# A change to a kernel

A Trainium2 kernel in Tile. Each change is traced through the code before it is run; then its result is given, and at the end why.

## The inputs

From the reference program:

~~~python
kernel_name = 'mk_conv_seq_d4_conv_nchw128_f8d26d'
~~~

The reference program's inputs, by name, type and shape:

~~~text
x: float32 [2, 128, 64, 64]
L0_conv_gn_w: float32 [128]
L0_conv_gn_b: float32 [128]
L0_conv_w_qkv: float32 [384, 128]
L0_conv_b_qkv: float32 [384]
L0_conv_w_proj: float32 [128, 128]
L0_conv_b_proj: float32 [128]
L1_conv_cv1_w: float32 [64, 128, 3, 3]
L1_conv_cv1_g: float32 [64]
L1_conv_cv1_b: float32 [64]
L1_conv_conv0_w: float32 [128, 64, 9, 9]
L1_conv_conv0_g: float32 [128]
L1_conv_conv0_b: float32 [128]
L1_conv_offx_w: float32 [18, 64, 3, 3]
L1_conv_offx_b: float32 [18]
L1_conv_offx_g: float32 [18]
L1_conv_offx_beta: float32 [18]
L1_conv_dscx_w: float32 [128, 64, 9]
L1_conv_dscx_b: float32 [128]
L1_conv_gnx_g: float32 [128]
L1_conv_gnx_b: float32 [128]
L1_conv_offy_w: float32 [18, 64, 3, 3]
L1_conv_offy_b: float32 [18]
L1_conv_offy_g: float32 [18]
L1_conv_offy_beta: float32 [18]
L1_conv_dscy_w: float32 [128, 64, 9]
L1_conv_dscy_b: float32 [128]
L1_conv_gny_g: float32 [128]
L1_conv_gny_b: float32 [128]
L1_conv_fuse_w: float32 [128, 384, 1, 1]
L1_conv_fuse_g: float32 [128]
L1_conv_fuse_b: float32 [128]
L2_conv_w1: float32 [128, 128, 3, 3]
L2_conv_b1: float32 [128]
L2_conv_w2: float32 [128, 128, 3, 3]
L2_conv_b2: float32 [128]
L3_conv_ln_w: float32 [128]
L3_conv_ln_b: float32 [128]
L3_conv_W_in: float32 [512, 128]
L3_conv_conv_w: float32 [256, 1, 4]
L3_conv_conv_b: float32 [256]
L3_conv_W_xp: float32 [40, 256]
L3_conv_W_dt: float32 [256, 8]
L3_conv_b_dt: float32 [256]
L3_conv_A_log: float32 [256, 16]
L3_conv_Dp: float32 [256]
L3_conv_W_out: float32 [128, 256]
L3_conv_W_fuse: float32 [128, 512]
L3_conv_b_fuse: float32 [128]
~~~

## The kernel

This version passes the check below. Parts that the changes do not touch are left out, as marked.

~~~python
from contextlib import ExitStack
import numpy as np
import concourse.bass as bass
import concourse.tile as tile
from concourse import mybir
from concourse.masks import make_identity
from concourse._compat import with_exitstack
F32 = mybir.dt.float32
F16 = mybir.dt.float16
BF16 = mybir.dt.bfloat16
F32R = mybir.dt.float32r
I32 = mybir.dt.int32
# ... lines 13 to 16 left out
P = 128
NB = 2
HW = 64
L = HW * HW
BLK = 512
NBLK = L // BLK
RB = BLK // HW
NH = 4
CH = P // NH
K9 = 9
KC = K9 // 2
HP = HW + 2
H8 = HW + 2 * KC
N_STATE = 16
# ... lines 31 to 42 left out
def interior(g, b, r0=0, rows=HW):
    return g.xa[:, b, 1 + r0 : 1 + r0 + rows, 1 : 1 + HW]
def columns(g, b, w0, n):
    return g.xa[:, b, 1 : 1 + HW, 1 + w0 : 1 + w0 + n].rearrange("p h w -> p w h")
def img(t):
    return t.rearrange("p (r w) -> p r w", w=HW)
def vec(g, name):
    i = VI[name]
    return g.vecs[:, i : i + 1]
# ... lines 52 to 74 left out
def layer0(g, I):
    nc, tc = g.nc, g.tc
    with ExitStack() as ctx:
# ... lines 78 to 92 left out
        with ExitStack() as pctx:
            pw = pctx.enter_context(tc.tile_pool(name="l0pw", bufs=1))
# ... lines 95 to 115 left out
            def group_norm(b):
# ... lines 117 to 124 left out
                for k in range(NBLK):
                    xv = interior(g, b, k * RB, RB)
# ... lines 127 to 142 left out
            def values(b, k):
                pv = psg.tile([P, BLK], F32, name="pm")
                for r in range(RB):
                    half = slice(64 * (r % 2), 64 * (r % 2) + 64)
                    nc.tensor.matmul(
                        pv[half, r // 2 * P : (r // 2 + 1) * P], g.xa[:, b, 1 + k * RB + r, 1 : 1 + HW], wv,
# ... lines 149 to 151 left out
                nc.scalar.copy(v32.rearrange("p c h d -> p (c h d)"), pv)
                dst = v3[b][:, 4 * k : 4 * k + 4]
                nc.scalar.copy(dst[:, :, :, 0:CH], v32)
                nc.gpsimd.tensor_sub(v32, v32, dst[:, :, :, 0:CH])
                nc.scalar.copy(dst[:, :, :, CH : 2 * CH], v32)
                return lambda: nc.gpsimd.tensor_sub(dst[:, :, :, 2 * CH : 3 * CH], v32, dst[:, :, :, CH : 2 * CH])
            with tc.manual_schedule():
                for b in range(NB):
                    group_norm(b)
                due = []
                for b in range(NB):
                    for k in range(NBLK):
                        for j in range(2):
                            f = rotated(b, k, j)
                            for f0 in due:
                                f0()
                            due = [f]
                        due.append(values(b, k))
                    if b == 0:
                        load_head(g, qd, kd, q4, k4, 0)
                for f0 in due:
                    f0()
            t4 = pw.tile([P, NB, 2], F32, name="t4")
# ... lines 175 to 181 left out
            hn = pw.tile([1, NB, 2, NH], F32, name="hn")
            nc.vector.tensor_copy(hn.rearrange("p b j h -> p (b j h)"), pn[0:1, : NB * 2 * NH])
            pr = pw.tile([1, NB, NH], F32, name="pr")
            nc.vector.tensor_mul(pr, hn[:, :, 0, :], hn[:, :, 1, :])
            ok = pw.tile([1, NB, NH], F32, name="ok")
            nc.vector.tensor_scalar(ok, pr, 81.0, None, ALU.is_lt)
            okm = pw.tile([1, 1], F32, name="okm")
# ... lines 189 to 195 left out
def load_head(g, qd, kd, q4, k4, n):
    b, h = divmod(n, NH)
    rows = slice(h * CH, (h + 1) * CH)
    src = kd[b][rows, :].rearrange("p (j r m) -> p j r m", r=4, m=P)
    for r in range(4):
        g.nc.sync.dma_start(k4[n % 2][r * CH : (r + 1) * CH], src[:, :, r, :])
        g.nc.sync.dma_start(q4[n % 2][r * CH : (r + 1) * CH, :], qd[b][rows, :])
def attend(g, v3, wpt, bo, qd, kd, q4, k4):
    nc, tc = g.nc, g.tc
    NS = L // P
    GR = 2
    with ExitStack() as ctx:
# ... lines 208 to 213 left out
        def scores(group):
            ps = pss.tile([P, GR, BLK], F32, name="ps")
            for i, (b, h, qb, kb) in enumerate(group):
                rows = slice((kb % 4) * CH, (kb % 4 + 1) * CH)
                nc.tensor.matmul(
                    ps[:, i, :], k4[h % 2][rows, kb // 4, :], q4[h % 2][rows, qb * BLK : (qb + 1) * BLK],
# ... lines 220 to 226 left out
        def weigh(group, e):
            nonlocal acc
            for i, (b, h, qb, kb) in enumerate(group):
                if kb == 0:
                    acc = psa.tile([P, BLK], F32, name="acc")
                nc.tensor.matmul(acc, v3[b][:, kb, h, :], e[:, i, :], start=(kb == 0), stop=(kb == NS - 1))
                if kb == NS - 1:
                    normalise(b, h, qb, acc)
                    if h == NH - 1:
                        done.append((b, qb))
        def normalise(b, h, qb, acc):
# ... lines 238 to 244 left out
            for j in range(3):
                rows = slice(32 * j, 32 * j + 32)
                nc.vector.tensor_tensor(parts[:, j, :], acc[rows], rec[rows], ALU.mult)
# ... lines 248 to 251 left out
        def project(b, qb):
            pp = pss.tile([P, GR, BLK], F32, name="ps")
            nc.tensor.matmul(pp[:, 0, :], wpt, att[b][:, qb * BLK : (qb + 1) * BLK], start=True, stop=True)
            xv = interior(g, b, qb * RB, RB)
            nc.vector.scalar_tensor_tensor(xv, img(pp[:, 0, :]), bo, xv, ALU.add, ALU.add)
        units = [
            (b, h, qb, kb) for b in range(NB) for h in range(NH) for qb in range(NBLK) for kb in range(NS)
        ]
        held, done = [], []
        for u in range(0, len(units), 4):
            if done and u % NS == 4 * 7:
                project(*done.pop(0))
            for i in range(u, u + 4, GR):
                held.append((units[i : i + GR], scores(units[i : i + GR])))
            if len(held) > 8 // GR:
                for i in range(u, u + 4, GR):
                    weigh(*held.pop(0))
# ... lines 269 to 275 left out
def attend_any(g, v3, wp3, bo, qd, kd, q4):
    nc, tc = g.nc, g.tc
    NS = L // P
    with ExitStack() as ctx:
        big = ctx.enter_context(tc.tile_pool(name="l0big", bufs=1))
        sm = ctx.enter_context(tc.tile_pool(name="l0sm", bufs=2))
        at = ctx.enter_context(tc.tile_pool(name="l0at", bufs=2))
# ... lines 283 to 287 left out
        for b in range(NB):
# ... lines 289 to 291 left out
            def scores(qt, h):
                rows = slice(h * CH, (h + 1) * CH)
                s16 = at.tile([P, L], F16, name="s16")
                mx = sm.tile([P, 4], F32, name="mx")
                for j in range(4):
                    ps = pss.tile([P, 2, BLK], F32, name="ps")
                    for i in range(2):
                        k0 = (2 * j + i) * BLK
                        nc.tensor.matmul(
                            ps[:, i, :],
                            qr[rows, qt * P : (qt + 1) * P],
                            kr[rows, k0 : k0 + BLK],
# ... lines 304 to 306 left out
                    nc.vector.tensor_scalar(
                        s16[:, j * 2 * BLK : (j + 1) * 2 * BLK],
                        ps.rearrange("p a b -> p (a b)"),
                        1.0, None, ALU.mult, ALU.max, accum_out=mx[:, j : j + 1],
# ... lines 311 to 315 left out
                nc.vector.tensor_scalar(nm, nm16, 8.0, None, ALU.add)
                e16 = at.tile([P, L], F16, name="e16s")
                return s16, nm, e16
            for qt in range(NS):
                aT = sm.tile([96, NH, P], F32, name="aT")
                for h in range(NH):
                    s16, nm, e16 = scores(qt, h)
                    nc.scalar.activation(e16, s16, AF.Exp, bias=nm)
                    pt = at.tile([P, NS, P], F16, name="pt")
# ... lines 325 to 331 left out
                    for s in range(NS):
                        nc.tensor.matmul(po, v3[b][:, s, h, :], pt[:, s, :], start=(s == 0), stop=(s == NS - 1))
# ... lines 334 to 336 left out
                    nc.vector.tensor_tensor(aT[:, h, :], po[0:96], rec, ALU.mult)
# ... lines 338 to 340 left out
                xv = interior(g, b, qt * 2, 2)
                nc.vector.scalar_tensor_tensor(xv, img(pp), bo, xv, ALU.add, ALU.add)
# ... lines 343 to 364 left out
def stem_and_wide(g, I, hz, fw):
    nc, tc = g.nc, g.tc
    RP = 16
    NP = HW // 2
    NQ = K9 // 3
    CW = (H8 - 2) // 2
    with ExitStack() as ctx:
        a = ctx.enter_context(tc.tile_pool(name="l1a", bufs=1))
        wk = ctx.enter_context(tc.tile_pool(name="l1awk", bufs=2))
# ... lines 374 to 376 left out
        w0 = a.tile([P, K9, NQ, 3, P], F32, name="w0")
# ... lines 378 to 383 left out
        for b in range(NB):
            nc.sync.dma_start(g.xs[b].rearrange("c (h w) -> c h w", w=HW), interior(g, b))
        w1 = a.tile([P, K9, NQ, P], F32, name="w1")
# ... lines 387 to 390 left out
        def wide_weights(t0):
            g0, g1, g2 = (w0[:, t0 : t0 + 3, :, x, :] for x in range(3))
            u = w1[:, t0 : t0 + 3]
            nc.vector.tensor_add(u, g0, g2)
            nc.vector.tensor_add(u, u, g1)
            nc.vector.tensor_scalar(u, u, 0.5, None, ALU.mult)
            nc.vector.tensor_sub(g1, u, g1)
        def stem(k):
            r0 = k * RB
            pc = ps.tile([P, BLK], F32, name="m")
            for t in range(9):
                dy, dx = divmod(t, 3)
                for b in range(NB):
                    nc.tensor.matmul(
                        pc[64 * b : 64 * b + 64, :], cw[:, t, :],
                        g.xa[:, b, r0 + dy : r0 + dy + RB, dx : dx + HW],
                        start=(t == 0), stop=(t == 8),
                    )
            nc.scalar.activation(
                hz[:, KC + r0 : KC + r0 + RB, KC : KC + HW], img(pc), AF.Gelu,
                bias=vec(g, "cv1_b"), scale=vec(g, "cv1_g"),
            )
            rows = hz[:, KC + r0 : KC + r0 + RB, :]
            for p in range(2):
                d = [rows[:, :, p + x : p + x + 2 * CW - 1 : 2] for x in range(3)]
                o = [t[:, p, r0 : r0 + RB, :] for t in comb]
# ... lines 417 to 419 left out
        def product(m, x, b, k):
            half = slice(64 * b, 64 * b + 64)
            for dy in sorted(range(K9), key=lambda d: abs(d - KC)):
                i0, i1 = max(0, KC - dy - k * RP), min(RP, HW + KC - dy - k * RP)
                for q in range(NQ):
                    x0 = 3 * q + (x > 0)
                    r0 = k * RP + i0 + dy - KC
                    src = comb[(0, 1, 2, 0)[x]][half, x0 % 2, r0 : r0 + i1 - i0, x0 // 2 : x0 // 2 + NP]
                    w = w1[half, dy, q, :] if x == 1 else w0[half, dy, q, (0, 0, 1, 2)[x], :]
                    yield lambda m=m, w=w, src=src, i0=i0, i1=i1, f=(dy == KC and q == 0), l=(dy == 2 * KC and q == NQ - 1): (
                        nc.tensor.matmul(m[:, i0 * NP : i1 * NP], w, src, start=f, stop=l)
                    )
        def fuse(k, o):
            for b in range(NB):
                for h in range(2):
                    pf = ps.tile([P, BLK], F32, name="m")
                    nc.tensor.matmul(pf, fw[:, 0, :], flat(o[b][:, h * RB : (h + 1) * RB, :]), start=True, stop=True)
                    xv = interior(g, b, k * RP + h * RB, RB)
                    if h:
                        nc.scalar.copy(xv, img(pf))
                    else:
                        nc.vector.tensor_copy(xv, img(pf))
        with tc.manual_schedule():
# ... lines 443 to 447 left out
            for k in range(HW // RP):
                m, y, o = {}, {}, {}
                for n, x in enumerate((1, 2, 0, 3)):
# ... lines 451 to 455 left out
                    for b in range(NB):
                        if x == 1:
                            m1 = wk.tile([P, BLK], F32, name=f"m1{b}", bufs=1)
                            nc.scalar.copy(m1, m[1, b])
                            y[b] = [wk.tile([P, BLK], F32, name=f"y{i}{b}") for i in range(2)]
                            y[b].append(m1)
                        elif x == 2:
                            nc.vector.tensor_add(y[b][0], y[b][2], m[2, b])
                            nc.vector.tensor_sub(y[b][1], y[b][2], m[2, b])
                        else:
# ... lines 466 to 468 left out
                            if x == 0:
                                o[b] = wk.tile([P, RP, HW], F32, name=f"o{b}", bufs=1)
                            nc.scalar.activation(
                                o[b][:, :, i::2], y[b][i].rearrange("p (r i) -> p r i", i=NP), AF.Silu,
                                bias=vec(g, "conv0_b"), scale=vec(g, "conv0_g"),
# ... lines 474 to 477 left out
            fuse(HW // RP - 1, ready)
def offsets(g, I, hz, pos):
    nc, tc = g.nc, g.tc
    with ExitStack() as ctx:
# ... lines 482 to 495 left out
        nc.vector.scalar_tensor_tensor(ob, ov[:, 0:1], ov[:, 1:2], ov[:, 2:3], ALU.mult, ALU.add)
        yt = a.tile([64, L], F32, name="yt")
        def conv(k):
            pc = ps.tile([P, BLK], F32, name="pc")
            for t in range(9):
                dy, dx = divmod(t, 3)
                x0 = KC - 1 + dx
                for e in range(2):
                    y0 = (k + e) * RB + KC - 1 + dy
# ... lines 505 to 509 left out
        def place(k, pc):
            th = sm.tile([P, BLK], F32, name="th")
            nc.scalar.activation(th, pc, AF.Tanh, bias=ob, scale=ov[:, 0:1])
# ... lines 513 to 518 left out
            for e in range(2):
                r0 = (k + e) * RB
                for di in range(2):
                    out = img(yt[32 * di : 32 * di + 32])
                    if di == 0:
                        out = out.rearrange("p w h -> p h w")
                    src = img(y0[64 * e + 32 * di : 64 * e + 32 * di + 32])
                    eng = nc.gpsimd if e else nc.vector
                    eng.tensor_scalar(out[:, r0 : r0 + RB, :], src, 0.0, HW - 1.0, ALU.max, ALU.min)
# ... lines 528 to 537 left out
def snakes(g, ctx, hz, pos, dsc, dsw, grp, fw):
    nc, tc = g.nc, g.tc
    CN = 4
    NT = KC
# ... lines 542 to 547 left out
    wk = ctx.enter_context(tc.tile_pool(name="l1wk", bufs=4))
    psb = ctx.enter_context(tc.tile_pool(name="l1psb", bufs=2, space=PSUM))
# ... lines 550 to 569 left out
    def positions(di, m):
        if di > 1:
            return
        hats[di, m] = wk.tile([P, 2, NT, CN, HW], F32, name="hats")
        for b in range(NB):
            for x in range(2):
                o = (32 * di + 9 * b + FAR * x) * L + m * CN * HW
                src = pos.rearrange("r x -> (r x)")[o : o + NT * (L - HW)].rearrange("(t x) -> t x", x=L - HW)
                nc.sync.dma_start(
                    hats[di, m][64 * b : 64 * b + 64, x].rearrange("p t i h -> p t (i h)"),
                    src[:, : CN * HW].partition_broadcast(64),
                )
    def hat(di, m):
        if di < 2:
            v = hats[di, m].rearrange("p x t i h -> p (x t i h)")
            nc.scalar.activation(v, v, AF.Abs, bias=vec(g, "npixel"))
            nc.vector.tensor_scalar(v, v, 1.0, 0.0, ALU.subtract, ALU.min)
    def sample(di, m, i):
        pf = [psf.tile([P, 2, NT, HW], F32, name="pf") for b in range(NB)]
        parts = []
        for j in range(2):
# ... lines 591 to 595 left out
            parts.append((j, t0, t1))
# ... lines 597 to 605 left out
        for b in range(NB):
# ... lines 607 to 610 left out
            for dst, src in todo:
                if b:
                    nc.vector.tensor_copy(dst, src)
                else:
                    nc.scalar.copy(dst, src)
    def convolve(di, j, st):
        acc = [psa.tile([P, RB, HW], F32, name=f"acd{b}") for b in range(NB)]
        for b in range(NB):
            half = slice(64 * b, 64 * b + 64)
            u0 = KC + j * RB
            src = (
# ... lines 622 to 624 left out
            nc.tensor.matmul(acc[b], dsc[half, di, :], src, start=True, stop=False)
        for b in range(NB):
            jobs = []
            for t in range(NT):
                i = 0
                while i < RB:
                    slot = (j * RB + i + t) % RING
                    n = min(RB - i, RING - slot)
                    jobs.append((t, i, i + n, slot))
# ... lines 634 to 640 left out
            nc.scalar.activation(o, flat(acc[b]), AF.Identity, bias=vec(g, f"dsc{'xy'[di]}_b"))
            nc.vector.bn_stats(st[:, b, j, :], o)
    def affine(di, st):
# ... lines 644 to 646 left out
        gamma, beta = (vec(g, f"gn{'xy'[di]}_{v}").to_broadcast([P, NB]) for v in "gb")
# ... lines 648 to 656 left out
        nc.scalar.activation(rs, pg[:, NB : 2 * NB], AF.Sqrt, bias=g.eps5)
# ... lines 658 to 662 left out
    def share(di, b, j, c):
        v = {}
        def silu():
            v["o"] = om.tile([P, BLK], F32, name="osil2")
            src = oraw[:, b, j * BLK : (j + 1) * BLK]
            nc.scalar.activation(v["o"], src, AF.Silu, bias=c[1][:, b : b + 1], scale=c[0][:, b : b + 1])
            v["p"] = psb.tile([P, BLK], F32, name="pb")
            nc.tensor.matmul(v["p"], fw[:, 1 + di, :], v["o"], start=True, stop=True)
        def add():
            v["f"] = columns(g, b, j * RB, RB) if di == 0 else interior(g, b, j * RB, RB)
            nc.vector.tensor_add(v["f"], v["f"], img(v["p"]))
            if di == 1:
                nc.scalar.activation(v["f"], v["f"], AF.Silu, bias=vec(g, "fuse_b"), scale=vec(g, "fuse_g"))
# ... lines 676 to 680 left out
        return silu, add, stats
    def in_turn(blocks):
        turns = []
        for n in range(len(blocks) + 2):
            turns.append([blocks[n - k][k] for k in range(3) if 0 <= n - k < len(blocks)])
        return turns
    with tc.manual_schedule():
# ... lines 688 to 692 left out
        for n in range(2 * NCH):
# ... lines 694 to 704 left out
                st0 = st
            if n == NCH:
                c = affine(0, st0)
                later = in_turn([share(0, b, j, c) for j in range(NBLK) for b in range(NB)])
            for _ in range(3):
                if later:
                    for f in later.pop(0):
                        f()
        c = affine(1, st)
        later = in_turn([share(1, b, j, c) for b in range(NB) for j in range(NBLK)])
        for fs in later:
            for f in fs:
                f()
def gate_stats(g, sm, b, st):
    nc = g.nc
    mv = sm.tile([P, 2], F32, name="mv2")
    nc.vector.bn_aggr(mv, st.rearrange("p k s -> p (k s)"))
    nc.vector.tensor_scalar(g.stat[:, b, 0:1], mv[:, 0:1], -1.0, None, ALU.mult)
# ... lines 723 to 828 stand in the diff
    ND = 3
    NNG = N_STATE // NJ
    HB = 3
    with ExitStack() as ctx:
        a = ctx.enter_context(tc.tile_pool(name="l3a", bufs=1))
        dr = ctx.enter_context(tc.tile_pool(name="l3dr", bufs=2, space=bass.MemoryType.DRAM))
        psd = ctx.enter_context(tc.tile_pool(name="l3psd", bufs=3, space=PSUM))
        psb = ctx.enter_context(tc.tile_pool(name="l3psb", bufs=2, space=PSUM))
        psy = ctx.enter_context(tc.tile_pool(name="l3psy", bufs=1, space=PSUM))
        psm = ctx.enter_context(tc.tile_pool(name="l3psm", bufs=2, space=PSUM))
        winz = a.tile([P, 2, P], F32, name="winz")
        nc.sync.dma_start(winz, I["winzT"])
        wxp = a.tile([P, 2, 40], F32, name="wxp")
        nc.sync.dma_start(wxp, I["wxpT"])
        wdt = a.tile([40, 2, P], F32, name="wdt")
        nc.sync.dma_start(wdt[32:40], I["wdtT"])
        am = a.tile([P, 2, 4, NNG], F32, name="am")
        nc.sync.dma_start(am, I["alog4"])
# ... lines 847 to 850 left out
        with ExitStack() as sctx:
# ... lines 852 to 856 left out
            for hf in range(2):
                pw = psb.tile([P, BLK], F32, name="pbc")
                nc.tensor.matmul(pw, wout[:, hf, :], wfu.rearrange("p d o -> p (d o)"), start=True, stop=True)
                nc.vector.tensor_copy(mt[:, hf].rearrange("p d o -> p (d o)"), pw)
            winx = st.tile([P, 2, P], F32, name="winx")
            nc.sync.dma_start(winx, I["winX"])
            for hf in range(2):
                pw = psb.tile([P, BLK], F32, name="pbc")
                for s in range(4):
                    ws = st.tile([P, P], F32, name="ws", bufs=2)
                    nc.vector.tensor_scalar(ws, winx[:, hf, :], vec(g, f"cw{hf}_{3 - s}"), None, ALU.mult)
                    nc.tensor.transpose(pw[:, s * P : (s + 1) * P], ws, g.ident)
                nc.vector.tensor_copy(wcs[:, hf].rearrange("p s o -> p (s o)"), pw)
        d4 = ctx.enter_context(tc.tile_pool(name="l3d4", bufs=2))
        wk = ctx.enter_context(tc.tile_pool(name="l3wk", bufs=4))
        up = ctx.enter_context(tc.tile_pool(name="l3u", bufs=2))
        ck = ctx.enter_context(tc.tile_pool(name="l3ck", bufs=2))
# ... lines 874 to 880 left out
        nc.vector.tensor_scalar(less, g.ident[0:32, 0:32], -1.0, None, ALU.mult)
# ... lines 882 to 885 left out
        for hf in range(2):
            nc.vector.tensor_scalar(ddp[:, hf, :], g.ident, vec(g, f"dp_{hf}"), None, ALU.mult)
# ... lines 888 to 890 left out
        def ln_mean(b, k):
            N[k, "mean"] = psm.tile([P, BLK], F32, name="pm3")
            nc.tensor.matmul(N[k, "mean"], onesm, interior(g, b, k * RB, RB), start=True, stop=True)
        def ln_square(b, k):
            if b == 0:
                t = wk.tile([P, 4, BLK], F32, name="db")
# ... lines 897 to 901 left out
            nc.vector.tensor_sub(img(xc), interior(g, b, k * RB, RB), img(N[k, "mean"]))
# ... lines 903 to 906 left out
        def ln_scale(b, k):
            nc.scalar.activation(N[k, "sq"], N[k, "var"], AF.Ln, bias=g.eps5)
            nc.scalar.activation(N[k, "sq"], N[k, "sq"], AF.Exp, scale=-0.5)
            nc.gpsimd.tensor_mul(N[k, "xc"], N[k, "xc"], N[k, "sq"])
        def ln_store(b, k):
            xn = xns[b]
            nc.scalar.activation(
                flat(xn[:, HB + k * RB : HB + (k + 1) * RB, :]), N[k, "xc"], AF.Identity, bias=vec(g, "ln_b"), scale=vec(g, "ln_w")
# ... lines 915 to 934 left out
        def window(blk, shift):
            b, nd, c = blk
            xn = xns[b]
            if dirs[nd][1]:
                r0 = HB - shift
                return xn[:, r0 : r0 + HW, c * RB : (c + 1) * RB].rearrange("p h w -> p w h")
            f0 = HB * HW + c * BLK - shift
            return flat(xn)[:, f0 : f0 + BLK]
        def shaped(blk, t):
            return img(t) if dirs[blk[1]][1] else t
# ... lines 945 to 950 left out
        def conv_silu(i):
            u = S[i]["u"] = up.tile([P, 2, BLK], F32, name="u")
            for hf in range(2):
                nc.scalar.activation(u[:, hf, :], S[i].pop(("pu", hf)), AF.Silu, bias=vec(g, f"cb_{hf}"))
            nc.scalar.preload_act_table_set("natural_log_exp_and_others")
        def zproj(i):
            S[i]["pz"] = []
            for hf in range(2):
                pz = psm.tile([P, BLK], F32, name="pm3")
                nc.tensor.matmul(shaped(blocks[i], pz), winz[:, hf, :], window(blocks[i], 0), start=True, stop=True)
                S[i]["pz"].append(pz)
        def zproj_silu(i):
            z = S[i]["z"] = up.tile([P, 2, BLK], F32, name="z")
            for hf, pz in enumerate(S[i].pop("pz")):
# ... lines 965 to 970 left out
        def xproj_copy(i):
            px = S[i].pop("px")
            S[i]["xd"] = ck.tile([40, BLK], F32, name="xd", bufs=1)
            nc.scalar.copy(S[i]["xd"], px[:40, :])
            bc = S[i]["bc"] = ck.tile([4 * N_STATE, BLK], F32R, name="bc")
            nc.scalar.copy(bc[0:32], px[0:32, :])
# ... lines 977 to 984 left out
        def rest_copy(i):
            nc.scalar.copy(S[i]["bc"][32:64], S[i].pop("pl")[0:32, :])
# ... lines 987 to 989 left out
        def softplus(i, hf):
            pdt = S[i].pop(("pdt", hf))
            dd = S[i]["dd", hf] = ck.tile([P, 2, BLK], F32, name="dd")
            nc.scalar.activation(dd[:, 1, :], pdt, AF.Abs, bias=vec(g, f"bdt_{hf}"))
            nc.scalar.activation(dd[:, 0, :], pdt, AF.Relu, bias=vec(g, f"bdt_{hf}"))
            nc.scalar.activation(dd[:, 1, :], dd[:, 1, :], AF.Exp, scale=-1.0)
            nc.scalar.activation(dd[:, 1, :], dd[:, 1, :], AF.Ln, bias=g.one)
# ... lines 997 to 1001 left out
        def spread_store(i, hf):
            S[i]["dx", hf] = dr.tile([P, 2, BLK], F32, name="dx")
            nc.sync.dma_start(S[i]["dx", hf], S[i].pop(("dd", hf)))
        def spread_load(i, hf):
            s_ = S[i]
            dx = s_.pop(("dx", hf))
            dd4 = d4.tile([P, 2, 4, BLK], F32, name="dd4")
            for x in range(2):
                src = dx[:, x, :].rearrange("(q c) t -> c q t", c=32)
                for j in range(NJ):
                    nc.sync.dma_start(dd4[32 * j : 32 * j + 32, x], src)
            s_["d4", hf] = dd4
        def weights(k):
# ... lines 1015 to 1018 left out
        def copies(i, x, ng):
            t = S[i][x, ng] = ck.tile([P, BLK], F32, name=f"{x}4_{ng}", bufs=1)
            r0 = NJ * ng + (N_STATE if x == "c" else 0)
            for j in range(NJ):
                nc.sync.dma_start(t[32 * j : 32 * j + 32], S[i]["bx"][r0 + j].partition_broadcast(32))
        def db_dve(k):
            i, hf, ng = groups[k]
            x, n = G[k], ND
            x["db"] = wk.tile([P, 4, BLK], F32, name="db")
            nc.vector.tensor_tensor(
                x["db"][:, :n, :], x.pop("pb").unsqueeze(1).to_broadcast([P, n, BLK]), S[i]["d4", hf][:, 1, :n, :], ALU.mult
            )
        def db_pool(k):
            i, hf, ng = groups[k]
            x, n = G[k], ND
            nc.gpsimd.tensor_tensor(
                x["db"][:, n:, :], S[i]["b", ng].unsqueeze(1).to_broadcast([P, 4 - n, BLK]), S[i]["d4", hf][:, 1, n:, :], ALU.mult
            )
        def expo(k, q):
            i, hf, ng = groups[k]
            da = psd.tile([P, BLK], F32, name="da")
            nc.scalar.activation(da, S[i]["d4", hf][:, 0, q, :], AF.Exp, scale=am[:, hf, q, ng : ng + 1])
            G[k]["da", q] = da
        def scan(k, q):
            i, hf, ng = groups[k]
            d0, d1 = G[k].pop(("da", q)), G[k]["db"][:, q, :]
            if dirs[blocks[i][1]][2]:
                d0, d1 = d0[:, ::-1], d1[:, ::-1]
            first = i % NBLK == 0
            nc.vector.tensor_tensor_scan(d1, d0, d1, 0.0 if first else hl[:, hf, ng, q, :], ALU.mult, ALU.add)
        def keep(k, h):
# ... lines 1050 to 1052 left out
            nc.scalar.copy(hl[:, hf, ng, qs], G[k]["db"][:, qs, last : last + 1])
# ... lines 1054 to 1068 left out
        def gate(i, hf):
            s_ = S[i]
            gt = s_["gt", hf] = ck.tile([P, BLK], F32, name="gt")
            nc.vector.tensor_tensor(gt, s_.pop(("y", hf)), s_["z"][:, hf, :], ALU.mult)
        def project(i):
# ... lines 1074 to 1076 left out
            s_["xv"] = columns(g, b, c * RB, RB) if dirs[nd][1] else interior(g, b, c * RB, RB)
            nc.tensor.matmul(img(pf), g.ident, s_["xv"], start=True, stop=False)
            for hf in range(2):
                nc.tensor.matmul(pf, mt[:, hf, dirs[nd][0], :], s_["gt", hf], start=False, stop=(hf == 1))
        def finish(i):
            b, nd, c = blocks[i]
            s_ = S.pop(i)
            if nd == 0:
                nc.scalar.activation(s_["xv"], img(s_["pf"]), AF.Identity, bias=vec(g, "b_fuse"))
            elif nd < 3:
                nc.scalar.copy(s_["xv"], img(s_["pf"]))
            else:
                res = ck.tile([P, BLK], F32, name="sq", bufs=1)
                nc.scalar.copy(res, s_["pf"])
# ... lines 1091 to 1101 left out
        def front_act(i, slot):
            if i < NBK:
                if slot == 0:
                    conv_silu(i)
                elif slot == 1:
                    xproj_copy(i)
                elif slot == 2:
                    softplus(i, 0)
                elif slot == 3:
                    softplus(i, 1)
                elif slot == 4:
                    rest_copy(i)
                elif slot == 5:
                    zproj_silu(i)
        def transfers(i, slot):
            if i < NBK:
                if slot == 2:
                    bc_store(i)
                elif slot == 4:
                    spread_store(i, 0)
                elif slot == 5:
# ... lines 1123 to 1130 left out
        def front_pe(i, slot):
            if i < NBK:
                if slot == 1:
                    xproj(i)
                elif slot == 2:
                    delta(i, 0)
                elif slot == 3:
                    delta(i, 1)
                elif slot == 4:
                    xproj_rest(i)
                elif slot == 5:
                    zproj(i)
            if i + 1 < NBK:
                if slot == 6:
                    begin(i + 1)
                elif slot == 7:
# ... lines 1147 to 1158 left out
        with tc.manual_schedule():
            tc.keep_in_program_order(nc.scalar.preload_act_table_set("natural_log_exp_and_others"))
            nc.scalar.activation(am, am, AF.Exp)
            nc.vector.tensor_scalar(am, am, -1.0, None, ALU.mult)
# ... lines 1163 to 1179 left out
            weights(0)
            weights(1)
# ... lines 1182 to 1187 left out
            for k in range(len(groups) + 6):
# ... lines 1189 to 1193 left out
                if k + 2 < len(groups):
                    weights(k + 2)
                for q in range(4):
# ... lines 1197 to 1202 left out
                    for j, hf in (((k - 5) // 8, 0), ((k - 9) // 8, 1)):
                        if q == 3 and 8 * j + 5 + 4 * hf == k and 0 <= j < NBK:
                            gate(j, hf)
# ... lines 1206 to 1215 left out
                if i >= 1 and i <= NBK:
                    if slot == 3:
                        project(i - 1)
                    elif slot == 4:
# ... lines 1220 to 1227 left out
def body(ctx, tc, I, out, layers=(0, 1, 2, 3), dump=None):
# ... lines 1229 to 1231 left out
    keep = ctx.enter_context(tc.tile_pool(name="keep", bufs=1))
    g.xa = keep.tile([P, NB, HP, HP], F32, name="xa")
    for b in range(NB):
        for k in range(4):
            src = I["x"][b, :, k * 2 * BLK : (k + 1) * 2 * BLK]
            nc.sync.dma_start(interior(g, b, k * 2 * RB, 2 * RB), src.rearrange("c (h w) -> c h w", w=HW))
    for e in (0, HP - 1):
        nc.gpsimd.memset(g.xa[:, :, e, :], 0.0)
        nc.gpsimd.memset(g.xa[:, :, 1 : HP - 1, e], 0.0)
    g.vecs = keep.tile([P, len(VEC)], F32, name="vecs")
    nc.scalar.dma_start(g.vecs, I["vecs"])
    g.ident = keep.tile([P, P], F32, name="ident")
    make_identity(nc, g.ident)
    cst = keep.tile([P, 4], F32, name="cst")
    for i, v in enumerate((1e-6, 1e-5, 1.0, 0.5)):
        nc.vector.memset(cst[:, i : i + 1], v)
    g.eps6, g.eps5, g.one, g.half = (cst[:, i : i + 1] for i in range(4))
    if 0 in layers:
# ... lines 1250 to 1256 stand in the diff
        g.gates = 1 in layers
        if 1 in layers:
            layer1(g, I)
        if 2 in layers:
            layer2(g, I)
        elif 1 in layers:
# ... lines 1263 to 1269 stand in the diff
        for b in range(NB):
            nc.sync.dma_start(out[b].rearrange("c (h w) -> c h w", w=HW), interior(g, b))
def _constants():
    dh = P // 2
    inv_freq = 1.0 / 10000.0 ** (np.arange(0, dh, 2, dtype=np.float32) / dh)
    f = np.arange(HW, dtype=np.float32)[:, None] * inv_freq[None, :]
    fh = np.broadcast_to(f[:, None, :], (HW, HW, P // 4))
    fw = np.broadcast_to(f[None, :, :], (HW, HW, P // 4))
    freqs = np.concatenate([fh, fw], axis=-1).reshape(L, dh)
    scale = 1.0 / np.sqrt(np.sqrt(CH))
    sign = np.tile(np.array([-1.0, 1.0], np.float32), P // 2)[:, None]
    cossin = scale * np.stack(
        [np.repeat(np.cos(freqs), 2, axis=1).T, sign * np.repeat(np.sin(freqs), 2, axis=1).T], axis=1
    )
    hsel = np.kron(np.eye(NH, dtype=np.float32), np.ones((CH, 1), np.float32))
    grp_mod = np.kron(np.full((P // 4, P // 4), 4.0 / P, np.float32), np.eye(4, dtype=np.float32))
    grp_div = np.kron(np.eye(P // 4, dtype=np.float32), np.full((4, 4), 0.25, np.float32))
    one = np.zeros((K9, K9), np.float32)
# ... lines 1288 to 1301 left out
def _arrays(i):
# ... lines 1303 to 1308 left out
    swap = lambda v: v.reshape(P // 2, 2, *v.shape[1:])[:, ::-1].reshape(v.shape)
    wq, wk, bq, bk = l0["w_qkv"][:P], l0["w_qkv"][P : 2 * P], l0["b_qkv"][:P], l0["b_qkv"][P : 2 * P]
    cols = {
# ... lines 1312 to 1314 left out
        "b1": l2["b1"], "b2": l2["b2"], "ln_w": l3["ln_w"], "ln_b": l3["ln_b"], "b_fuse": l3["b_fuse"],
# ... lines 1316 to 1323 left out
    taps = lambda w: w.transpose(1, 2, 3, 0).reshape(w.shape[1], -1, w.shape[0])
# ... lines 1325 to 1334 left out
    a = {
        "x": i["x"].reshape(NB, P, L),
        "vecs": np.stack([cols[n] for n in VEC], axis=1),
        "wqkT": np.stack([wq.T, swap(wq).T, wk.T, swap(wk).T], axis=1), "wvT": l0["w_qkv"][2 * P :].T,
        "wprojT": l0["w_proj"].T, "wproj3": np.concatenate([l0["w_proj"].reshape(P, NH, CH).transpose(2, 1, 0)] * 3), "bv": l0["b_qkv"][2 * P :],
# ... lines 1340 to 1342 left out
        "w1T": taps(l2["w1"]), "w2T": taps(l2["w2"]),
# ... lines 1344 to 1353 left out
def kernel(**inputs):
# ... lines 1355 to 1358 left out
    for name, a in _arrays(inputs).items():
        arrays[f"in_{name}"] = a
        aps[name] = nc.dram_tensor(f"in_{name}", a.shape, mybir.dt.from_np(a.dtype), kind="ExternalInput").ap()
# ... lines 1362 to 1366 left out
~~~

## The check

Each version is built for the chip and then run in the instruction-level simulator with its race detector on. The run must end, and the outputs must be finite and agree with the reference within bounds. A version can fail by a data race, a semaphore race, a deadlock, NaN or inf, wrong values, a read of memory that it has not written, or a refusal by the build. The simulator fills memory that was never written with NaN and refuses most reads of bytes that still belong to an earlier tile. Tile gives a tile its slot at its first write; tiles of one tag take their slots in the order in which the code first writes them, while other ready work may be reordered; a deadlock over slots is found when the kernel is built. The race detector takes semaphore waits and drains, with what follows from them, as order. Queue order serves between TensorE's matmuls and transposes, except in the row-tile case below; on another engine it does not order a compute instruction's write after an earlier compute instruction's read, whatever the distance. It also counts as data races, when nothing orders them, two engines on one PSUM bank and 32-partition quadrant, reads included; two matmuls from different row tiles of one tiling mode into one bank and quadrant; and two Pool instructions in which different Q7 cores both read or both write the same 16 partitions, the cores being counted from each operand's start partition. A wait on an engine's compute instruction covers its earlier compute instructions. Most reads of SBUF or PSUM bytes last written under another tensor's name are refused, padding included.

## Change 1, to the kernel above

~~~diff
--- before.py
+++ after.py
@@ -723,106 +723,170 @@
     den = sm.tile([P, 1], F32, name="den")
     nc.vector.tensor_scalar(den, mv[:, 1:2], 4.0 * L / (L - 1.0), 4.0e-4, ALU.mult, ALU.add)
     nc.vector.reciprocal(g.stat[:, b, 1:2], den)
-def gate(g, b, r0, rows, e, xr, eng):
+def gate(g, b, r0, rows, e, xr, dst, view, eng):
     nc = g.nc
     nc.sync.dma_start(xr, g.xs[b][:, r0 * HW : (r0 + rows) * HW])
     fu = interior(g, b, r0, rows)
     nc.scalar.activation(img(e), fu, AF.Square, bias=g.stat[:, b, 0:1])
     nc.scalar.activation(e, e, AF.Sigmoid, bias=g.half, scale=g.stat[:, b, 1:2])
     nc.vector.tensor_mul(img(e), img(e), fu)
-    eng.tensor_add(fu, img(xr), img(e))
-def pair_weights(g, I, pool, stage):
+    eng.tensor_add(dst, view(xr), view(e))
+def quad_weights(g, u, raw, scale):
     nc = g.nc
-    g.pw = []
-    for n, scale in ((1, 1.0), (2, 1.0 / 3.0)):
-        raw = stage.tile([P, 3, 3, P], F32, name=f"raw{n}")
-        nc.scalar.dma_start(raw.rearrange("p y x o -> p (y x) o"), I[f"w{n}T"])
-        u = pool.tile([P, 3, 4, P], F32, name=f"u{n}")
-        nc.vector.tensor_add(u[:, :, 3, :], raw[:, :, 0, :], raw[:, :, 2, :])
-        nc.vector.tensor_add(u[:, :, 1, :], u[:, :, 3, :], raw[:, :, 1, :])
-        nc.vector.tensor_sub(u[:, :, 2, :], u[:, :, 3, :], raw[:, :, 1, :])
-        nc.vector.tensor_scalar(u[:, :, 1:3, :], u[:, :, 1:3, :], 0.5 * scale, None, ALU.mult)
-        for x in (0, 2):
-            nc.vector.tensor_scalar(u[:, :, x + x // 2, :], raw[:, :, x, :], scale, None, ALU.mult)
-        g.pw.append(u)
+    g0, g1, g2 = (raw[:, :, x, :] for x in range(3))
+    nc.vector.tensor_add(u[:, :, 0, :], g0, g2)
+    nc.vector.tensor_add(u[:, :, 1, :], u[:, :, 0, :], g1)
+    nc.vector.tensor_sub(u[:, :, 2, :], u[:, :, 0, :], g1)
+    nc.vector.tensor_scalar(u[:, :, 1:3, :], u[:, :, 1:3, :], -scale / 6.0, None, ALU.mult)
+    nc.vector.scalar_tensor_tensor(u[:, :, 0, :], g2, 4.0, g0, ALU.mult, ALU.add)
+    nc.vector.scalar_tensor_tensor(u[:, :, 3, :], g1, 2.0, u[:, :, 0, :], ALU.mult, ALU.add)
+    nc.vector.scalar_tensor_tensor(u[:, :, 4, :], g1, -2.0, u[:, :, 0, :], ALU.mult, ALU.add)
+    nc.vector.tensor_scalar(u[:, :, 3:5, :], u[:, :, 3:5, :], scale / 24.0, None, ALU.mult)
+    nc.vector.tensor_scalar(u[:, :, 0, :], g0, 0.25 * scale, None, ALU.mult)
+    nc.vector.tensor_scalar(u[:, :, 5, :], g2, scale, None, ALU.mult)
 def layer2(g, I):
     nc, tc = g.nc, g.tc
-    RP = 16
-    NP = HW // 2
+    RP = 32
+    NQ = HW // 4
+    NS = NQ + 1
+    NK = HW // RP
+    NX = 6
     with ExitStack() as ctx:
         a = ctx.enter_context(tc.tile_pool(name="l2a", bufs=1))
-        wk = ctx.enter_context(tc.tile_pool(name="l2wk", bufs=2))
+        wk = ctx.enter_context(tc.tile_pool(name="l2wk", bufs=1))
         ps = ctx.enter_context(tc.tile_pool(name="l2ps", bufs=8, space=PSUM))
         b23 = a.tile([P, 1], F32, name="b23")
         nc.vector.tensor_scalar(b23, vec(g, "b2"), 1.0 / 3.0, None, ALU.mult)
-        v = [[a.tile([P, 4, HP, NP], F32, name=f"v{j}{b}") for b in range(NB)] for j in range(2)]
-        for j in range(2):
-            for b in range(NB):
-                for e in (0, HP - 1):
-                    nc.gpsimd.memset(v[j][b][:, :, e, :], 0.0)
-        mid = [a.tile([P, RP, HP], F32, name=f"mid{i}") for i in range(2)]
-        for t in mid:
-            for e in (0, HP - 1):
-                nc.gpsimd.memset(t[:, :, e], 0.0)
-        def combine(dst, k, src):
-            o = dst[:, :, 1 + k * RP : 1 + (k + 1) * RP, :]
-            d = [src[:, :, i : i + 2 * NP - 1 : 2] for i in range(4)]
-            nc.vector.tensor_add(o[:, 1], d[1], d[2])
-            nc.vector.tensor_sub(o[:, 2], d[2], d[1])
-            nc.gpsimd.tensor_sub(o[:, 0], d[0], d[2])
-            nc.gpsimd.tensor_sub(o[:, 3], d[1], d[3])
+        v = [[a.tile([P, NX, HP, NQ], F32, name=f"v{j}{b}") for b in range(NB)] for j in range(2)]
+        mid = [a.tile([P, 4, RP, NS], F32, name=f"mid{i}") for i in range(2)]
+        raw = mid[1].rearrange("p c r i -> p (c r i)")[:, : 9 * P]
+        nc.sync.dma_start(raw, I["w2T"].rearrange("p t o -> p (t o)"))
+        u2 = a.tile([P, 3, NX, P], F32, name="u2")
+        weights = (g.u1, u2)
+        first = [
+            v[1][b].rearrange("p x r i -> p (x r i)")[:, : 4 * HW * NS].rearrange("p (c r i) -> p c r i", r=HW, i=NS)
+            for b in range(NB)
+        ]
+        image = [
+            g.xa[:, b].rearrange("p r w -> p (r w)")[:, : 4 * HW * NS].rearrange("p (c r i) -> p c r i", r=HW, i=NS)
+            for b in range(NB)
+        ]
+        def inner(t):
+            return t[:, :, :, 0:NQ]
+        def by_column(t):
+            return t.rearrange("p (r i c) -> p c r i", i=NQ, c=4)
+        def rows_of(t):
+            return t.rearrange("p (r i) -> p r i", i=NQ)
+        def columns_of(src, r0, n):
+            flat_src = src.rearrange("p c r i -> p (c r i)")
+            base = (3 * src.shape[2] + r0) * NS - 1
+            d = [flat_src[:, base : base + n * NS].rearrange("p (r i) -> p r i", i=NS)[:, :, 0:NQ]]
+            d += [src[:, c, r0 : r0 + n, 0:NQ] for c in range(4)]
+            return d + [src[:, 0, r0 : r0 + n, 1:NS]]
+        def differences(src, r0, n, t=None):
+            d = columns_of(src, r0, n)
+            t = t or [rows_of(wk.tile([P, BLK], F32, name=f"g{i}"))[:, :n, :] for i in range(2)]
+            nc.gpsimd.tensor_sub(t[0], d[0], d[2])
+            nc.gpsimd.tensor_sub(t[1], d[5], d[3])
+            return t
+        def combine(dst, at, src, r0, n, t):
+            d = columns_of(src, r0, n)
+            o = [dst[:, x, 1 + at : 1 + at + n, :] for x in range(NX)]
+            d42, d31, h = (rows_of(wk.tile([P, BLK], F32, name=f"t{i}"))[:, :n, :] for i in range(3))
+            stt = nc.vector.scalar_tensor_tensor
+            stt(o[2], d[2], -4.0, d[4], ALU.mult, ALU.add)
+            stt(h, d[1], -4.0, d[3], ALU.mult, ALU.add)
+            nc.vector.tensor_add(o[1], o[2], h)
+            nc.vector.tensor_sub(o[2], o[2], h)
+            nc.vector.tensor_sub(d42, d[4], d[2])
+            nc.vector.tensor_sub(d31, d[3], d[1])
+            stt(o[3], d31, 2.0, d42, ALU.mult, ALU.add)
+            stt(o[4], d31, -2.0, d42, ALU.mult, ALU.add)
+            stt(o[0], t[0], 4.0, d42, ALU.mult, ALU.add)
+            stt(o[5], d31, -4.0, t[1], ALU.mult, ALU.add)
         def gated(b, k):
+            r0, r1 = (0, 17, 33, 49, 64)[k : k + 2]
+            n = r1 - r0
+            dst = first[b][:, :, r0:r1, 0:NQ]
             if g.gates:
-                t = v[1][1][:, k, 1:65, :].rearrange("p r i -> p (r i)")
-                gate(g, b, k * RP, RP, t[:, :1024], t[:, 1024:], nc.gpsimd if b else nc.vector)
-        def image_rows(b, k):
-            return g.xa[:, b, 1 + k * RP : 1 + (k + 1) * RP, :]
+                t = wk.tile([P, 2, 17 * HW], F32, name="gt")
+                gate(g, b, r0, n, t[:, 0, : n * HW], t[:, 1, : n * HW], dst, by_column, nc.gpsimd if b else nc.vector)
+            else:
+                nc.vector.tensor_copy(dst, interior(g, b, r0, n).rearrange("p r (i c) -> p c r i", c=4))
+            places = [v[0][b][:, x, 1 + r0 : 1 + r1, :] for x in (0, 5)]
+            combine(v[0][b], r0, first[b], r0, n, differences(first[b], r0, n, places))
+        def settle(b):
+            nc.scalar.copy(image[b], first[b])
         def block(step, j, b, k):
             m = {}
-            for x in (1, 2, 0, 3):
+            for x in (1, 2, 3, 4, 0, 5):
                 m[x] = ps.tile([P, BLK], F32, name="m")
                 for dy in range(3):
                     r0 = k * RP + dy
                     nc.tensor.matmul(
-                        m[x], g.pw[j][:, dy, x, :], v[j][b][:, x, r0 : r0 + RP, :].rearrange("p r i -> p (r i)"),
+                        m[x], weights[j][:, dy, x, :], v[j][b][:, x, r0 : r0 + RP, :].rearrange("p r i -> p (r i)"),
                         start=(dy == 0), stop=(dy == 2),
                     )
-            m1 = wk.tile([P, BLK], F32, name="m1")
-            nc.scalar.activation(m1, m[1], AF.Identity, bias=vec(g, "b1") if j == 0 else b23)
-            y = [wk.tile([P, BLK], F32, name=f"y{i}") for i in range(2)]
-            nc.vector.tensor_add(y[0], m1, m[2])
-            nc.vector.tensor_sub(y[1], m1, m[2])
-            nc.vector.tensor_add(y[0], y[0], m[0])
-            nc.vector.tensor_sub(y[1], y[1], m[3])
-            pairs = [t.rearrange("p (r i) -> p r i", i=NP) for t in y]
+            s, p = (wk.tile([P, BLK], F32, name=f"m{i}", bufs=2) for i in range(2))
+            d, q = (wk.tile([P, BLK], F32, name=f"t{i}") for i in (3, 4))
+            nc.scalar.activation(s, m[1], AF.Identity, bias=vec(g, "b1") if j == 0 else b23)
+            nc.scalar.copy(p, m[3])
+            nc.vector.tensor_sub(d, s, m[2])
+            nc.vector.tensor_add(s, s, m[2])
+            nc.vector.tensor_sub(q, p, m[4])
+            nc.vector.tensor_add(p, p, m[4])
+            t = mid[k % 2]
+            y = [t[:, c, :, 0:NQ] for c in range(4)]
+            stt = nc.vector.scalar_tensor_tensor
+            stt(y[1], rows_of(q), 2.0, rows_of(d), ALU.mult, ALU.add)
+            stt(y[2], rows_of(p), 4.0, rows_of(s), ALU.mult, ALU.add)
+            stt(d, q, 8.0, d, ALU.mult, ALU.add)
+            nc.vector.tensor_add(s, s, p)
+            nc.vector.tensor_add(y[0], rows_of(s), rows_of(m[0]))
+            nc.vector.tensor_add(y[3], rows_of(d), rows_of(m[5]))
+            xv = image[b][:, :, k * RP : (k + 1) * RP, 0:NQ]
             if j == 0:
-                t = mid[k % 2]
-                for i in range(2):
-                    nc.scalar.activation(t[:, :, 1 + i : 1 + i + 2 * NP - 1 : 2], pairs[i], AF.Relu)
-                combine(v[1][b], k, t)
+                nc.scalar.activation(inner(t), inner(t), AF.Relu)
+                where = (v[1][b], k * RP, t, 0, RP)
+            elif step < 2:
+                nc.vector.tensor_add(xv, xv, inner(t))
+                where = (v[0][b], k * RP, image[b], k * RP, RP)
             else:
-                rows = image_rows(b, k)
-                for i in range(2):
-                    xv = rows[:, :, 1 + i : 1 + i + 2 * NP - 1 : 2]
-                    nc.gpsimd.tensor_add(xv, xv, pairs[i])
-                if step < 2:
-                    combine(v[0][b], k, rows)
-                else:
-                    xv = rows[:, :, 1 : 1 + HW]
-                    nc.scalar.activation(xv, xv, AF.Relu)
-        NK = HW // RP
+                nc.vector.tensor_add(inner(t), inner(t), xv)
+                if k == NK - 1:
+                    for n in range(NK):
+                        out = interior(g, b, n * RP, RP).rearrange("p r (i c) -> p c r i", c=4)
+                        nc.scalar.activation(out, inner(mid[n]), AF.Relu)
+                where = None
+            if due:
+                combine(*due.pop())
+            if where:
+                due.append((*where, differences(*where[2:])))
+        due = []
         with tc.manual_schedule():
-            for k in range(NK):
+            for b in range(NB):
+                nc.gpsimd.memset(first[b][:, :, :, NQ:], 0.0)
+                for e in (0, HP - 1):
+                    nc.gpsimd.memset(v[0][b][:, :, e, :], 0.0)
+            nc.gpsimd.memset(mid[0][:, :, :, NQ:], 0.0)
+            for k in range(4):
                 gated(0, k)
-                combine(v[0][0], k, image_rows(0, k))
+            settle(0)
+            quad_weights(g, u2, raw.rearrange("p (y x o) -> p y x o", y=3, x=3), 1.0 / 3.0)
+            nc.gpsimd.memset(mid[1][:, :, :, NQ:], 0.0)
             for step in range(3):
                 for j in range(2):
                     for b in range(NB):
+                        if step == 0 and j == 0:
+                            for e in (0, HP - 1):
+                                nc.gpsimd.memset(v[1][b][:, :, e, :], 0.0)
                         for k in range(NK):
                             block(step, j, b, k)
                             if step == j == b == 0:
-                                gated(1, k)
-                                combine(v[0][1], k, image_rows(1, k))
+                                gated(1, 2 * k)
+                                gated(1, 2 * k + 1)
+                        if step == j == b == 0:
+                            settle(1)
 def layer3(g, I, out):
     nc, tc = g.nc, g.tc
     NJ = 4
@@ -1250,7 +1314,10 @@
         layer0(g, I)
     with tc.tile_pool(name="l2w", bufs=1) as pool:
         with tc.tile_pool(name="l2stage", bufs=1) as stage:
-            pair_weights(g, I, pool, stage)
+            raw = stage.tile([P, 9, P], F32, name="raw")
+            nc.scalar.dma_start(raw, I["w1T"])
+            g.u1 = pool.tile([P, 3, 6, P], F32, name="u1")
+            quad_weights(g, g.u1, raw.rearrange("p (y x) o -> p y x o", x=3), 1.0)
         dr = ctx.enter_context(tc.tile_pool(name="dr", bufs=1, space=bass.MemoryType.DRAM))
         g.xs = [dr.tile([P, L], F32, name=f"xs{b}") for b in range(NB)]
         g.stat = pool.tile([P, NB, 2], F32, name="stat")
@@ -1263,7 +1330,7 @@
             with tc.tile_pool(name="l1g", bufs=1) as gp:
                 t = gp.tile([P, 2, L], F32, name="t")
                 for b in range(NB):
-                    gate(g, b, 0, HW, t[:, 0], t[:, 1], nc.vector)
+                    gate(g, b, 0, HW, t[:, 0], t[:, 1], interior(g, b), img, nc.vector)
     if 3 in layers:
         layer3(g, I, out)
     else:
~~~

### Trace

1. Diff, in order.
 - `gate` gains `dst` and `view`; the final add writes `dst`.
 - `pair_weights` (4 products per pair) becomes `quad_weights` (6 products per four columns).
 - `layer2`: RP 32, NQ 16, NS 17, NK 2, NX 6. `wk` goes to bufs=1 with tags g0, g1, t0–t4, gt, and m0, m1 at two slots. `v` becomes [P,6,66,16] and `mid` [P,4,32,17].
 - New aliases: `raw` in `mid[1]`, `first[b]` in `v[1][b]`, `image[b]` in `g.xa[:, b]`.
 - A one-deep list `due` delays `combine`. The PSUM tag "m" keeps 8 slots, with 6 tiles per block.
 - `body` builds `g.u1` from `raw`; the layer1-only gate call passes `interior(g, b), img`.

2. Is the arithmetic a true four-output transform? Columns d0..d5 are x[4i-1]..x[4i+4].
 - `combine`: o1 = d4-4d2+d3-4d1; o2 = d4-4d2-d3+4d1; o3, o4 = d4-d2±2(d3-d1). o0 = 4(d0-d2)+d4-d2 = 4d0-5d2+d4. o5 = d5-d3-4(d3-d1) = 4d1-5d3+d5.
 - Weights: g0/4, -(g0±g1+g2)/6, (g0±2g1+4g2)/24, g2. `u[:, :, 0, :]` is scratch and is rewritten as `0.25 * scale` times g0 after its last scratch use.
 - Outputs: y0 = s+p+m0, y1 = d+2q, y2 = s+4p, y3 = d+8q+m5. `stt(d, q, 8.0, d, ...)` follows the y1 read and `tensor_add(s, s, p)` follows y2, so both see the right operands. The bias enters through `s`, so once in each y; `b23` and the 1/3 scale agree. All six rows match the standard matrices.

3. Does d0 index properly? `base = (3 * src.shape[2] + r0) * NS - 1`. For `first` (64 rows) with r0=0 it is 3263: plane 2, row 63, column 16, a pad. With r0=17 it is plane 3, row 16, column 16, also a pad. Then i=1..15 reads plane 3 columns 0..14. For `mid` base is 96*17-1 = 1631, a pad again. d5 is plane 0 columns 1..16, the last a pad. Pads are zeroed by `memset(first[b][:, :, :, NQ:], 0.0)` and the two `mid` memsets; `settle` copies them into `image`. Later writes take only 0:NQ, so the zeros persist.

4. Do the aliases fit? `image` needs 4*64*17 = 4352 of 66*66 = 4356 elements. `first` needs 4352 of 6336. `raw` needs 1152 of 2176. All lie under the owner's own tile, so no foreign-name read arises.

5. Is `g.xa` overwritten too early? `gate` reads `fu` from the interior. All four `gated(0, k)` precede `settle(0)`. For b=1, block k=0 calls gated(1,0), gated(1,1), block k=1 calls gated(1,2), gated(1,3), and only then comes `settle(1)`. These views belong to one tile, so Tile adds the cross-engine waits. Closed by the placement of `settle`.

6. Is `first[b]` destroyed before use? The first writes of `v[1][0]` as transform data are its edge memsets, placed before block(0,0,0,0) and after `settle(0)`. The first delayed combine into `v[1][0]` is in block k=1. `v[1][1]` is zeroed at the b=1 trip, after `settle(1)`. Its combines come later still.

7. Is anything unwritten in v? Gated pieces 0–17, 17–33, 33–49, 49–64 fill rows 1..64 of all six planes, planes 0 and 5 first by the Pool differences in `places`. Rows 0 and 65 are memset. Blocks read rows 0..33 and 32..65. Each rhs is 32*16 = 512 columns, one bank.

8. Does the delay leave a block reading stale v?
 - First trips: block(b0,k0) queues v[1][0] rows 1–32; block(b0,k1) emits it and queues the next half; block(b1,k0) emits that. Block(j1,b0,k0) reads a complete v[1][0], then emits v[1][1]'s last half before block(j1,b1,k0).
 - Middle: step 1 opens with v[0][1]'s last half pending; it is emitted at the end of block(j0,b0,k0), two blocks ahead of its reader.
 - Last: step 2, j=1 sets `where = None`; its first block drains `due`. Nothing is left over.

9. Can the delayed source be overwritten? Block k writes `mid[k % 2]`, while the pending combine reads the other one. With an `image` source, those rows change only a step later. g0/g1 have one slot: `combine(*due.pop())` consumes the old pair before `differences` first writes the new one. gated(1, ·) between passes `places`, so it does not take g0/g1. t0–t2 are consumed within each combine, t3/t4 within each block. No slot cycle appears.

10. PSUM: six tiles in eight slots let the next block start two. Its third waits for m[1], released by the ScalarE read; later ones wait for ScalarE's read of m[3] and for VectorE reads of finished groups. Those reads depend only on earlier work. Distinct live tiles hold distinct banks, each tile is read by one engine, and Tile makes that read wait for the tile's matmuls and the slot's next matmuls wait for that read, so the bank × quadrant collision rule the Trainium skill gives in "PSUM — Partial Sum Buffer" is kept.

11. Final write: `interior(g, b, ...)` overlaps `image[b]`. At k=1 both `mid` halves already include `xv`, and only then are n=0,1 stored. The later y writes of b=1 into `mid` are write-after-read that Tile tracks. The borders of `xa` now hold leftovers, but the printed layer3 reads take `interior` or `columns` only.

12. Operand legality: VectorE instructions reading PSUM take one PSUM input each; Pool touches SBUF only. The widest patterns are [P,4,n,16], three free dims, within the 4-D operand of "SBUF — State Buffer" and the three 3-D patterns for tensor_tensor. All operands start at partition 0, so neither quadrant holds nor different Pool cores arise.

13. Space: v 101376, mid 17408, u1+u2 18432, gt 8704, g and t tags 14336, m0/m1 8192, xa 34848: 203296 bytes of about 208 KiB. About 9.5 KiB remain for ident (512), vecs and small constants.

14. `raw` in `mid[1]`: the DMA writes it, `quad_weights` reads it, and the pad memset and the first y writes come after. `u2` is first read at j=1. Ordered by tile dependencies.

15. Weighing: no fault was found. The riskiest new access is `image` over the padded `g.xa`, closed by `settle(1)` standing after the last `gated(1, 2 * k + 1)` and by the final store waiting for `k == NK - 1`. What remains is the fp32 growth of the larger transform against an unseen bound, and left-out readers of the borders. The forecast is a pass.

Verdict before the run: it passes the check (chance of passing: 80 in 100).

### Result

The version passed the check.

## Why change 1 passed

A near version deadlocked:

~~~text
DeadlockException: Deadlock detected!
Tile g0_39339 (needed by I-39341, InstTensorTensor from kernel.py::789) is waiting for a slot of tag 'g0' (without tag= or offset=, a tile's tag is its name) of pool 'l2wk' (bufs=1); all of that tag's slots are held by g0_39329.
Tile gt_39437 (needed by I-39438, InstDMACopy from kernel.py::728) is waiting for a slot of tag 'gt' (without tag= or offset=, a tile's tag is its name) of pool 'l2wk' (bufs=1); all of that tag's slots are held by gt_39356.
If the tiles on a line above must be live at the same time, raise bufs= for their tag or give some of them another tag.
  line 1429, in kernel: with tile.TileContext(nc) as tc:
~~~

From that version to this one:

~~~diff
--- before.py
+++ after.py
@@ -784,7 +784,7 @@
             d += [src[:, c, r0 : r0 + n, 0:NQ] for c in range(4)]
             return d + [src[:, 0, r0 : r0 + n, 1:NS]]
-        def differences(src, r0, n):
+        def differences(src, r0, n, t=None):
             d = columns_of(src, r0, n)
-            t = [rows_of(wk.tile([P, BLK], F32, name=f"g{i}"))[:, :n, :] for i in range(2)]
+            t = t or [rows_of(wk.tile([P, BLK], F32, name=f"g{i}"))[:, :n, :] for i in range(2)]
             nc.gpsimd.tensor_sub(t[0], d[0], d[2])
             nc.gpsimd.tensor_sub(t[1], d[5], d[3])
@@ -814,5 +814,6 @@
             else:
                 nc.vector.tensor_copy(dst, interior(g, b, r0, n).rearrange("p r (i c) -> p c r i", c=4))
-            combine(v[0][b], r0, first[b], r0, n, differences(first[b], r0, n))
+            places = [v[0][b][:, x, 1 + r0 : 1 + r1, :] for x in (0, 5)]
+            combine(v[0][b], r0, first[b], r0, n, differences(first[b], r0, n, places))
         def settle(b):
             nc.scalar.copy(image[b], first[b])
~~~

The easiest place to break is the pair of one-slot tags `g0` and `g1`. `due.append((*where, differences(*where[2:])))` fills them at the end of a block. They stay held until the next block's `combine(*due.pop())`.

In the trip `step == j == b == 0`, `gated(1, 2 * k)` and `gated(1, 2 * k + 1)` run between those two points. In this version `places`, planes 0 and 5 of `v[0][b]`, makes `t = t or [...]` skip the tiles. `combine` then writes `o[0]` and `o[5]` over the same elements, each in the one instruction that reads it as `t[0]` or `t[1]`.

In the near version `gated` called `differences` without `places`. `g0_39339`, needed by the `InstTensorTensor` I-39341, waited for `g0_39329`. That is likely the pair pending from block k=0. Its releasing combine is written after `gated`, and `tc.manual_schedule()` did not bring it forward.

The `gt` line likely follows. For b=1 the gate's last add is on Pool, behind the blocked subtraction, so `gt_39356` is never freed for `gt_39437`. The deciding rule is in the message: "all of that tag's slots are held", with `bufs=1`.

On a chip. No chip run of this version is shown, and a pass in the simulator leaves that open.

The trace in hindsight. The forecast was right. Step 9 decided it: it saw one slot for g0/g1, the pending pair, and that the gated call "passes `places`, so it does not take g0/g1". That is the exact line the near version lacked, although step 15 named `image` as the riskiest access instead. The recounts agree: base 3263 and 1631, 4352 of 4356 elements, and 203296 bytes of about 212,800, which leaves about 9,500. The pass settles the doubts left in step 15, the bound on the larger transform and the left-out readers of the borders, for the simulator's inputs only. The small constants of step 13 were not all summed; the build accepted them.

To carry over. When a delayed consumer keeps a one-slot tile live across a call, check whether any helper called in between first writes a tile of that tag; giving that helper its final destination as scratch removes the wait.
